# A change to a kernel

A Trainium2 kernel in raw Bass. Each change is traced through the code before it is run; then its result is given, and at the end why.

## The inputs

From the reference program:

~~~python
kernel_name = 'mk_macaron_d4_jaxref_r8_278f67'
~~~

The reference program's inputs, by name, type and shape:

~~~text
L0_attn_x: float32 [1, 2048, 128]
L0_attn_Wq: float32 [128, 1024]
L0_attn_Wk: float32 [128, 256]
L0_attn_Wv: float32 [128, 256]
L0_attn_Wconv: float32 [1536, 4]
L0_attn_Wa: float32 [128, 16]
L0_attn_Walpha: float32 [128, 16]
L0_attn_Wb: float32 [128, 4]
L0_attn_A_log: float32 [16]
L0_attn_dt_bias: float32 [16]
L0_attn_norm_w: float32 [64]
L0_attn_Wo: float32 [1024, 128]
L0_ffn_router_w: float32 [8, 128]
L0_ffn_router_b: float32 [8]
L0_ffn_expert_w: float32 [8, 128, 128]
L0_ffn_expert_b: float32 [8, 128]
L1_attn_W_in: float32 [128, 384]
L1_attn_b_in: float32 [384]
L1_attn_W_out: float32 [128, 128]
L1_attn_b_out: float32 [128]
L1_ffn_rw1: float32 [128, 128]
L1_ffn_rb1: float32 [128]
L1_ffn_rw2: float32 [128, 8]
L1_ffn_rb2: float32 [8]
L1_ffn_we1: float32 [8, 128, 512]
L1_ffn_be1: float32 [8, 512]
L1_ffn_we2: float32 [8, 512, 128]
L1_ffn_be2: float32 [8, 128]
L2_attn_guidance_trajectories: float32 [64, 128]
L2_ffn_router_gate: float32 [8, 128]
L2_ffn_w_gate: float32 [8, 512, 128]
L2_ffn_router_up: float32 [8, 128]
L2_ffn_w_up: float32 [8, 512, 128]
L2_ffn_router_down: float32 [8, 512]
L2_ffn_w_down: float32 [8, 128, 512]
L3_attn_a: float32 [128]
L3_attn_b: float32 [128]
L3_attn_w_out: float32 [128, 128]
L3_attn_b_out: float32 [128]
L3_ffn_router_w: float32 [128, 16]
L3_ffn_wg_r: float32 [16, 128, 32]
L3_ffn_wu_r: float32 [16, 128, 32]
L3_ffn_wd_r: float32 [16, 32, 128]
L3_ffn_wg_s: float32 [2, 128, 64]
L3_ffn_wu_s: float32 [2, 128, 64]
L3_ffn_wd_s: float32 [2, 64, 128]
~~~

## The kernel

This version passes the check below. Parts that the changes do not touch are left out, as marked.

~~~python
import numpy as np
import concourse.bass as bass
from concourse import mybir
from contextlib import ExitStack
F32 = mybir.dt.float32
BF16 = mybir.dt.bfloat16
ACT = mybir.ActivationFunctionType
ALU = mybir.AluOpType
AX = mybir.AxisListType
P = 128
D = 128
T = 2048
TB = 512
NB = T // TB
# ... lines 15 to 20 left out
        self.sem, self.start = sem, LEAD
    def at(self, n):
        return n + (self.start + 1)
# ... lines 24 to 29 left out
        self.bank = [psum[:, b * TB:(b + 1) * TB] for b in range(8)]
# ... lines 31 to 54 left out
class Norm:
    def __init__(self, k, st, xn, left=0, apart=False, variance_bank=1, early=False):
        self.k, self.xn, self.left, self.early = k, xn, left, early
# ... lines 58 to 65 left out
        self.spread = k.counter("ln_spread")
        self.normed = k.counter("ln_normed")
# ... lines 68 to 75 left out
    def pe_centre(self, pe, n):
        if self.early:
            pe.wait_ge(self.copied.sem, self.copied.at(n - 1))
        else:
            pe.wait_ge(self.normed.sem, self.normed.at(n - 1))
        pe.matmul(self.k.bank[0][:, :], self.k.centre[:, :], self.k.x[:, bass.ts(n, TB)],
                  start=True, stop=True).then_inc(self.centred.sem, 1)
    def act_square(self, act, n):
        act.wait_ge(self.centred.sem, self.centred.at(n))
        act.activation(self.square[:, :], self.k.bank[0][:, :], ACT.Square).then_inc(self.squared.sem, 1)
        copy = act.activation(self.here(n) if self.apart is None else self.apart[:, :], self.k.bank[0][:, :], ACT.Copy)
        if self.early:
            copy.then_inc(self.copied.sem, 1)
    def pe_variance(self, pe, n):
        if self.early:
            pe.wait_ge(self.normed.sem, self.normed.at(n - 1))
# ... lines 92 to 96 left out
    def act_deviation(self, act, n):
        act.wait_ge(self.variance.sem, self.variance.at(n))
        act.activation(self.sd[:, :], self.bank1[:, 0:P], ACT.Sqrt,
                       bias=self.k.ln_eps[:, :]).then_inc(self.deviation.sem, 1)
    def dve_invert(self, dve, n):
        dve.wait_ge(self.deviation.sem, self.deviation.at(n))
        dve.reciprocal(self.sd[:, :], self.sd[:, :]).then_inc(self.inverted.sem, 1)
    def pe_spread(self, pe, n):
        pe.wait_ge(self.inverted.sem, self.inverted.at(n))
        for j in range(TPB):
            mm = pe.matmul(self.bank1[:, j * P:(j + 1) * P], self.k.ident[:, 32 * j:32 * j + 1].to_broadcast([P, P]),
                           self.sd[:, :], start=True, stop=True)
        mm.then_inc(self.spread.sem, 1)
    def dve_norm(self, dve, n, scale=None):
        dve.wait_ge(self.spread.sem, self.spread.at(n))
        here = self.here(n) if self.apart is None else self.xn[:, :]
        centred = here if self.apart is None else self.apart[:, :]
        if scale is None:
            last = dve.tensor_tensor(here, self.bank1[:, :], centred, ALU.mult)
        else:
            last = dve.scalar_tensor_tensor(here, self.bank1[:, :], scale, centred, ALU.mult, ALU.mult)
        last.then_inc(self.normed.sem, 1)
class Route:
    def __init__(self, k, st, name, experts, routers, topk, denominator, rows, bias=None):
        self.k, self.E, self.R, self.topk, self.denominator, self.bias = k, experts, routers, topk, denominator, bias
# ... lines 122 to 141 left out
    def act_logits_out(self, act, n):
        act.wait_ge(self.logits.sem, self.logits.at(n))
        src = self.k.bank[1][0:self.W, :]
        if self.bias is None:
            act.activation(self.logT[0:self.W, :], src, ACT.Copy).then_inc(self.logits_out.sem, 1)
        else:
            act.activation(self.logT[0:self.W, :], src, ACT.Identity, bias=self.bias).then_inc(self.logits_out.sem, 1)
    def pe_by_token(self, pe, n):
        pe.wait_ge(self.logits_out.sem, self.logits_out.at(n))
        for j in range(TPB):
            mm = pe.transpose(self.k.bank[1][:, j * P:(j + 1) * P], self.logT[:, j * P:(j + 1) * P],
                              self.k.ident[:, :])
        mm.then_inc(self.by_token.sem, 1)
    def dve_weights(self, dve, n):
        self.dve_choose(dve, n)
        self.dve_weigh(dve, n)
    def by_group(self, t):
        return t[:, :, :].rearrange("p j (r e) -> p (j r) e", e=self.E)
    def dve_choose(self, dve, n):
        k, E, G, W, g = self.k, self.E, self.G, self.W, self.by_group
# ... lines 162 to 191 left out
    def dve_weigh(self, dve, n):
        E, G, W, g = self.E, self.G, self.W, self.by_group
# ... lines 194 to 220 left out
    def act_exp(self, act, n):
        act.wait_ge(self.shifted.sem, self.shifted.at(n))
        act.activation(self.expo[:, :, :], self.shift[:, :, :], ACT.Exp).then_inc(self.exped.sem, 1)
# ... lines 224 to 229 left out
    def act_rows(self, act, n):
        act.wait_ge(self.turned.sem, self.turned.at(n))
        act.activation(self.rows[:, bass.ts(n, TB)], self.k.bank[1][:, 0:TB // 2].bitcast(BF16),
                       ACT.Copy).then_inc(self.rows_ready.sem, 1)
def two_ahead(eng, main, steps, route_step, norm_step):
    for step in range(steps):
        norm_step(0, step)
    for step in range(steps):
# ... lines 238 to 240 left out
        for step in range(steps):
# ... lines 242 to 259 left out
def top1_ffn(k, w, loads=()):
    nc, E = k.nc, 8
    with ExitStack() as s:
        st = lambda name, shape, dt=F32: s.enter_context(nc.sbuf_tensor(k.fresh(name), shape, dt))
        xn = st("xn", [P, T])
        rows = k.rows
        scaled = st("scaled", [P, 2, TB])
        norm = Norm(k, st, xn, variance_bank=5)
        route = Route(k, st, "route", E, 1, 1, "all", rows, bias=w["router_b"])
        spread, scale, used = (k.counter(x) for x in ("spread", "scaled", "expert_used"))
        y_ready, x_done = k.counter("y_ready"), k.counter("x_done")
# ... lines 271 to 274 left out
        def _(pe):
            def logits(n):
                pe.wait_ge(norm.normed.sem, norm.normed.at(n))
                pe.matmul(k.bank[1][0:E, :], w["router"], xn[:, bass.ts(n, TB)],
                          start=True, stop=True).then_inc(route.logits.sem, 1)
# ... lines 280 to 293 left out
            def put_weights(n, e):
                pe.wait_ge(scale.sem, scale.at(n * E + e - 2))
                if e == 0:
                    pe.wait_ge(route.rows_ready.sem, route.rows_ready.at(n))
                pe.matmul(k.bank[2 + e % 2][:, :], k.selector[E][:, e, :], rows[:, bass.ts(n, TB)],
                          start=True, stop=True).then_inc(spread.sem, 1)
            def expert(n, e):
                if e == E:
                    return
                if e == 0:
                    put_weights(n, 0)
                    pe.wait_ge(x_done.sem, x_done.at(n - 1))
                if e < E - 1:
                    put_weights(n, e + 1)
                pe.wait_ge(scale.sem, scale.at(n * E + e))
                pe.matmul(bank_y[:, :], w["expert_w"][:, e, :], scaled[:, e % 2, :],
                          start=(e == 0), stop=False).then_inc(used.sem, 1)
                if e == E - 1:
# ... lines 312 to 314 left out
                    mm.then_inc(y_ready.sem, 1)
# ... lines 316 to 332 left out
        def _(dve):
# ... lines 334 to 343 left out
            def expert(n, e):
                if e == E:
                    return add_to_x(n)
                dve.wait_ge(spread.sem, spread.at(n * E + e))
                dve.wait_ge(used.sem, used.at(n * E + e - 2))
                dve.tensor_tensor(scaled[:, e % 2, :], xn[:, bass.ts(n, TB)], k.bank[2 + e % 2][:, :],
                                  ALU.mult).then_inc(scale.sem, 1)
            def add_to_x(n):
                dve.wait_ge(y_ready.sem, y_ready.at(n))
                xb = k.x[:, bass.ts(n, TB)]
                dve.scalar_tensor_tensor(xb, bank_y[:, :], 0.5, xb, ALU.mult, ALU.add).then_inc(x_done.sem, 1)
# ... lines 355 to 358 left out
def top2_silu_ffn(k, w, loads=()):
    nc, E, C = k.nc, 8, 4
    with ExitStack() as s:
        st = lambda name, shape, dt=F32: s.enter_context(nc.sbuf_tensor(k.fresh(name), shape, dt))
        xn = st("xn", [P, T])
# ... lines 364 to 368 left out
        norm = Norm(k, st, xn)
        route = Route(k, st, "route", E, 1, 2, "chosen", rows, bias=w["rb2"])
        spread, spread_out = k.counter("spread"), k.counter("spread_out")
        r_pre, r_hid = k.counter("router_pre"), k.counter("router_hidden")
        pre, act_done = k.counter("hidden_pre"), k.counter("hidden_done")
        y_ready, x_done = k.counter("y_ready"), k.counter("x_done")
# ... lines 375 to 377 left out
        def _(pe):
            def prepare(n, step):
                if step == 0:
                    norm.pe_centre(pe, n)
                elif step == 1:
                    norm.pe_variance(pe, n)
                elif step == 2:
                    pe.wait_ge(norm.normed.sem, norm.normed.at(n))
                    pe.matmul(k.bank[1][:, :], w["rw1"], xn[:, bass.ts(n, TB)],
                              start=True, stop=True).then_inc(r_pre.sem, 1)
                elif step == 3:
                    pe.wait_ge(r_hid.sem, r_hid.at(n))
                    pe.matmul(k.bank[1][0:E, :], w["rw2"], router_hidden[:, :],
                              start=True, stop=True).then_inc(route.logits.sem, 1)
                elif step == 4:
                    route.pe_by_token(pe, n)
                elif step == 6:
                    route.pe_turn_back(pe, n)
            def first_layer(n, e):
                for c in range(C):
                    i = n * (E * C) + (e * C + c)
                    pe.wait_ge(act_done.sem, act_done.at(i - 2))
                    pe.matmul(k.bank[4 + c % 2][:, :], w["we1"][:, e, c, :], xn[:, bass.ts(n, TB)],
                              start=True, stop=True).then_inc(pre.sem, 1)
            def second_layer(n, e):
                pe.wait_ge(spread_out.sem, spread_out.at(n * E + e - 1))
                if e == 0:
                    pe.wait_ge(route.rows_ready.sem, route.rows_ready.at(n))
                pe.matmul(k.bank[2][:, :], k.selector[E][:, e, :], rows[:, bass.ts(n, TB)],
                          start=True, stop=True).then_inc(spread.sem, 1)
                pe.wait_ge(x_done.sem, x_done.at(n * E + e - 2))
                for c in range(C):
                    pe.wait_ge(act_done.sem, act_done.at(n * (E * C) + (e * C + c)))
                    mm = pe.matmul(k.bank[6 + e % 2][:, :], w["we2"][:, e, c, :], hidden[:, e % 2, c, :],
                                   start=(c == 0), stop=(c == C - 1))
                mm.then_inc(y_ready.sem, 1)
            def expert(n, e, nxt):
# ... lines 415 to 418 left out
                if e == 2 and nxt:
                    norm.pe_spread(pe, n + 1)
                second_layer(n, e)
            for step in range(8):
                if step == 2:
                    norm.pe_spread(pe, 0)
                prepare(0, step)
            with pe.Fori(0, NB - 1) as n:
                for e in range(E):
                    expert(n, e, True)
                    prepare(n + 1, e)
            for e in range(E):
                expert(NB - 1, e, False)
        @block.scalar
        def _(act):
            def prepare(n, step):
                if step == 0:
                    norm.act_square(act, n)
                elif step == 1:
                    norm.act_deviation(act, n)
                elif step == 2:
                    act.wait_ge(r_pre.sem, r_pre.at(n))
                    act.activation(router_hidden[:, :], k.bank[1][:, :], ACT.Silu,
                                   bias=w["rb1"]).then_inc(r_hid.sem, 1)
                elif step == 3:
                    route.act_logits_out(act, n)
                elif step == 5:
                    route.act_exp(act, n)
                elif step == 6:
                    route.act_rows(act, n)
            def hidden_of(n, e):
                act.wait_ge(y_ready.sem, y_ready.at(n * E + e - 2))
                for c in range(C):
                    act.wait_ge(pre.sem, pre.at(n * (E * C) + (e * C + c)))
                    act.activation(hidden[:, e % 2, c, :], k.bank[4 + c % 2][:, :], ACT.Silu,
                                   bias=w["be1"][:, e * C + c:e * C + c + 1]).then_inc(act_done.sem, 1)
            def expert(n, e):
                if e == 0:
                    hidden_of(n, 0)
                if e < E - 1:
                    hidden_of(n, e + 1)
                act.wait_ge(spread.sem, spread.at(n * E + e))
                act.wait_ge(x_done.sem, x_done.at(n * E + e - 2))
                act.activation(weight[:, e % 2, :], k.bank[2][:, :], ACT.Copy).then_inc(spread_out.sem, 1)
            for step in range(8):
                prepare(0, step)
            with act.Fori(0, NB - 1) as n:
                for e in range(E):
                    expert(n, e)
                    prepare(n + 1, e)
            for e in range(E):
                expert(NB - 1, e)
        @block.vector
        def _(dve):
            def prepare(n, step):
                if step == 1:
                    norm.dve_invert(dve, n)
                    norm.dve_norm(dve, n)
                elif step == 5:
                    route.dve_weights(dve, n)
            def expert(n, e):
                xb = k.x[:, bass.ts(n, TB)]
                if e == 0:
                    dve.scalar_tensor_tensor(xb, xn[:, bass.ts(n, TB)], 0.5, xb, ALU.mult, ALU.add)
                dve.drain()
                dve.wait_ge(y_ready.sem, y_ready.at(n * E + e))
                dve.wait_ge(spread_out.sem, spread_out.at(n * E + e))
                dve.scalar_tensor_tensor(weighted[:, :], k.bank[6 + e % 2][:, :], w["be2"][:, e:e + 1],
                                         weight[:, e % 2, :], ALU.add, ALU.mult)
                dve.drain()
                dve.scalar_tensor_tensor(xb, weighted[:, :], 0.5, xb, ALU.mult,
                                         ALU.add).then_inc(x_done.sem, 1)
            for step in range(8):
                prepare(0, step)
            with dve.Fori(0, NB - 1) as n:
                for e in range(E):
                    expert(n, e)
                    prepare(n + 1, e)
            for e in range(E):
                expert(NB - 1, e)
    norm.passed()
    route.passed()
    k.passed({"spread": NB * E, "spread_out": NB * E, "router_pre": NB, "router_hidden": NB,
              "hidden_pre": NB * E * C, "hidden_done": NB * E * C, "y_ready": NB * E, "x_done": NB * E})
def top2_linear_ffn(k, w, loads=()):
    nc, E, C = k.nc, 8, 4
    with ExitStack() as s:
        st = lambda name, shape, dt=F32: s.enter_context(nc.sbuf_tensor(k.fresh(name), shape, dt))
        xn = st("xn", [P, T])
# ... lines 508 to 514 stand in the diff
        norm = Norm(k, st, xn)
        route = Route(k, st, "route", E, 2, 2, "chosen", rows)
        down_route = Route(k, st, "down_route", E, 1, 2, "chosen", down_rows)
        spread, scale = k.counter("spread"), k.counter("scaled")
        gate_ready, up_ready, gate_silu, inter_ready = (
            k.counter(x) for x in ("gate_ready", "up_ready", "gate_silu", "inter_ready"))
        down_spread, down_spread_out = k.counter("down_spread"), k.counter("down_spread_out")
# ... lines 522 to 545 stand in the diff
                if i == 0:
# ... lines 547 to 681 stand in the diff
                dve.drain()
                dve.wait_ge(y_ready.sem, y_ready.at(n * E + e))
                dve.wait_ge(down_spread_out.sem, down_spread_out.at(n * E + e))
# ... lines 685 to 709 stand in the diff
    route.passed()
    down_route.passed()
    k.passed({"spread": NB * 2 * E, "scaled": NB * 2 * E, "gate_ready": NB * C, "up_ready": NB * C,
              "gate_silu": NB * C, "inter_ready": NB * C, "down_spread": NB * E, "down_spread_out": NB * E,
              "y_ready": NB * E, "x_done": NB * E})
def shared_routed_ffn(k, w, loads=()):
    nc, E, C = k.nc, 16, 4
    with ExitStack() as s:
        st = lambda name, shape, dt=F32: s.enter_context(nc.sbuf_tensor(k.fresh(name), shape, dt))
        xn = st("xn", [P, T])
        rows = k.rows
        gated = st("gated", [P, 2, TB])
        product = st("product", [P, TB])
        hidden = st("hidden", [P, 2, TB])
        norm = Norm(k, st, xn, variance_bank=7)
        route = Route(k, st, "wide_route", E, 1, 2, "chosen+1e-9", rows)
        spread = k.counter("spread")
        gate_ready, up_ready, gate_silu, inter_ready = (
            k.counter(x) for x in ("gate_ready", "up_ready", "gate_silu", "inter_ready"))
        used, y_ready, x_done = k.counter("expert_used"), k.counter("y_ready"), k.counter("x_done")
        bank_y = k.bank[3]
        C1 = C + 1
        block = s.enter_context(nc.Block())
        load_meanwhile(k, block, loads)
        @block.tensor
        def _(pe):
            def norm_step(n, step):
                if step == 0:
                    norm.pe_centre(pe, n)
                elif step == 1:
                    norm.pe_variance(pe, n)
                elif step == 3:
                    norm.pe_spread(pe, n)
            def route_step(n, step):
                if step == 0:
                    pe.wait_ge(norm.normed.sem, norm.normed.at(n))
                    pe.matmul(k.bank[1][0:E, :], w["router"], xn[:, bass.ts(n, TB)],
                              start=True, stop=True).then_inc(route.logits.sem, 1)
                elif step == 1:
                    route.pe_by_token(pe, n)
                elif step == 3:
                    route.pe_turn_back(pe, n)
            def gate_up(n, c):
                i = n * C1 + c
                pe.wait_ge(inter_ready.sem, inter_ready.at(i - (1 if c == 0 else 2)))
                pe.matmul(k.bank[4 + c % 2][:, :], w["gate"][:, c, :], xn[:, bass.ts(n, TB)],
                          start=True, stop=True).then_inc(gate_ready.sem, 1)
                pe.wait_ge(inter_ready.sem, inter_ready.at(i - 1))
                if c == 0:
                    pe.wait_ge(route.rows_ready.sem, route.rows_ready.at(n))
                if c < C:
                    pe.matmul(k.bank[2][:, :], k.chunk_selector[:, c, :], rows[:, bass.ts(n, TB)],
                              start=True, stop=True).then_inc(spread.sem, 1)
                pe.matmul(k.bank[6][:, :], w["up"][:, c, :], xn[:, bass.ts(n, TB)],
                          start=True, stop=True).then_inc(up_ready.sem, 1)
            def down(n, c):
                pe.wait_ge(inter_ready.sem, inter_ready.at(n * C1 + c))
                if c == 0:
                    pe.wait_ge(x_done.sem, x_done.at(n - 1))
                mm = pe.matmul(bank_y[:, :], w["down"][:, c, :], hidden[:, c % 2, :],
                               start=(c == 0), stop=(c == C)).then_inc(used.sem, 1)
                return mm
            def chunk(n, c):
                if c == C1:
                    return
                gate_up(n, c)
                if c > 0:
                    down(n, c - 1)
                if c == C:
                    down(n, C)
            two_ahead(pe, chunk, C1, route_step, norm_step)
        @block.scalar
        def _(act):
            def norm_step(n, step):
                if step == 0:
                    norm.act_square(act, n)
                elif step == 1:
                    norm.act_deviation(act, n)
            def route_step(n, step):
                if step == 0:
                    route.act_logits_out(act, n)
                elif step == 2:
                    route.act_exp(act, n)
                elif step == 4:
                    route.act_rows(act, n)
            def chunk(n, c):
# ... lines 796 to 798 left out
                act.wait_ge(gate_ready.sem, gate_ready.at(i))
                act.wait_ge(inter_ready.sem, inter_ready.at(i - (1 if c == 0 else 2)))
                act.activation(gated[:, c % 2, :], k.bank[4 + c % 2][:, :], ACT.Silu).then_inc(gate_silu.sem, 1)
            two_ahead(act, chunk, C1, route_step, norm_step)
        @block.vector
        def _(dve):
            def norm_step(n, step):
                if step == 2:
                    norm.dve_invert(dve, n)
                elif step == 4:
                    norm.dve_norm(dve, n)
            def route_step(n, step):
                if step == 1:
                    route.dve_choose(dve, n)
                elif step == 2:
                    route.dve_weigh(dve, n)
            def chunk(n, c):
# ... lines 816 to 818 left out
                dve.wait_ge(gate_silu.sem, gate_silu.at(i))
                dve.wait_ge(up_ready.sem, up_ready.at(i))
                dve.wait_ge(used.sem, used.at(i - (1 if c == 0 else 2)))
                if c < C:
                    dve.tensor_tensor(product[:, :], gated[:, c % 2, :], k.bank[6][:, :], ALU.mult)
                    dve.drain()
                    dve.wait_ge(spread.sem, spread.at(n * C + c))
                    dve.tensor_tensor(hidden[:, c % 2, :], product[:, :], k.bank[2][:, :],
                                      ALU.mult).then_inc(inter_ready.sem, 1)
                else:
                    dve.tensor_tensor(hidden[:, c % 2, :], gated[:, c % 2, :], k.bank[6][:, :],
                                      ALU.mult).then_inc(inter_ready.sem, 1)
            def add_to_x(n):
                dve.wait_ge(used.sem, used.at(n * C1 + C))
                xb = k.x[:, bass.ts(n, TB)]
                dve.scalar_tensor_tensor(xb, bank_y[:, :], 0.5, xb, ALU.mult, ALU.add).then_inc(x_done.sem, 1)
# ... lines 835 to 839 left out
def scan_attention(k, w):
    nc = k.nc
    with ExitStack() as s:
        st = Carve(k.big_upper)
# ... lines 844 to 846 left out
        norm = Norm(k, st, driven)
        tanh_done, scanned = k.counter("scan_input"), k.counter("scanned")
        y_ready, x_done = k.counter("y_ready"), k.counter("x_done")
        block = s.enter_context(nc.Block())
        @block.tensor
        def _(pe):
            def project(n):
                pe.wait_ge(scanned.sem, scanned.at(n))
                pe.wait_ge(x_done.sem, x_done.at(n - 1))
                pe.matmul(k.bank[2][:, :], w["w_out"], y[:, bass.ds(n * TB + 1, TB)],
                          start=True, stop=True).then_inc(y_ready.sem, 1)
# ... lines 858 to 874 left out
        def _(dve):
# ... lines 876 to 884 left out
            def add_to_x(n):
                dve.wait_ge(y_ready.sem, y_ready.at(n))
                xb = k.x[:, bass.ts(n, TB)]
                dve.scalar_tensor_tensor(xb, k.bank[2][:, :], w["b_out"], xb, ALU.add,
                                         ALU.add).then_inc(x_done.sem, 1)
# ... lines 890 to 898 left out
def window_attention(k, w):
    nc, G = k.nc, 64
    H = WIN
    with ExitStack() as s:
        st = Carve(k.big_upper)
        xn = st("xn", [P, T + 1])
# ... lines 905 to 920 left out
        norm = Norm(k, Carve(k.probs), xn, left=1)
# ... lines 922 to 933 left out
        def _(pe):
            def body(n, nxt):
# ... lines 936 to 960 left out
        def _(act):
# ... lines 962 to 965 left out
            def body(n, nxt):
                act.wait_ge(s_diff.sem, s_diff.at(n + 1))
                act.activation(square[:, :], diff[:, :], ACT.Square).then_inc(s_square.sem, 1)
                act.wait_ge(s_sum.sem, s_sum.at(n))
                act.activation(size[:, :], k.bank[2][:, :], ACT.Sqrt).then_inc(s_size.sem, 1)
                act.drain()
                act.activation(weight[:, bass.ds(n * TB + H, TB)], size[:, :], ACT.Tanh, scale=2.0).then_inc(s_weight.sem, 1)
                act.wait_ge(s_dots.sem, s_dots.at(n))
                act.activation(expo[0:G, :], k.bank[4][0:G, :], ACT.Exp, scale=gscale[:, :]).then_inc(s_exp.sem, 1)
                if nxt:
                    norm.act_square(act, n + 1)
                    norm.act_deviation(act, n + 1)
# ... lines 978 to 983 left out
        def _(dve):
# ... lines 985 to 992 left out
            def body(n, first, nxt):
# ... lines 994 to 1064 left out
def softmax_attention(k, w, scratch):
# ... lines 1066 to 1068 left out
    STEPS = GROUPS * QB
    SCALE = HD ** -0.5
    TILES_OF = KT * GH
    PAIRS_OF = 2 * GH * TPB
# ... lines 1073 to 1076 left out
    with ExitStack() as s:
        st = lambda name, shape, dt=F32: s.enter_context(nc.sbuf_tensor(k.fresh(name), shape, dt))
        xn = k.big_tail[:, 0:T]
# ... lines 1080 to 1089 left out
        norm = Norm(k, early, xn, early=True)
# ... lines 1091 to 1122 left out
        with nc.Block() as block:
# ... lines 1124 to 1257 left out
            def _(pe):
                def prepare(n):
                    pe.wait_ge(norm.normed.sem, norm.normed.at(n))
                    if n + 1 < NB:
                        norm.pe_variance(pe, n + 1)
                    for j in range(2):
                        if j == 1 and n + 2 < NB:
                            norm.pe_centre(pe, n + 2)
                        if j == 1 and n + 1 < NB:
                            norm.pe_spread(pe, n + 1)
                        pe.wait_ge(out.sem, out.at(2 * n + j - 2))
                        pe.matmul(k.bank[2 + j][:, :], w["qk"][:, j, :], xn[:, n * TB:(n + 1) * TB],
                                  start=True, stop=True).then_inc(pre.sem, 1)
                    pe.wait_ge(v_out.sem, v_out.at(n - 1))
                    for t in range(TPB):
                        mm = pe.matmul(k.bank[4][:, t * P:(t + 1) * P], xn[:, n * TB + t * P:n * TB + (t + 1) * P], w["v"],
                                       start=True, stop=True)
                    mm.then_inc(v_pre.sem, 1)
# ... lines 1276 to 1312 left out
                def project(i, before):
                    pe.wait_ge(normalised.sem, normalised.at(i))
                    pe.wait_ge(row_max.sem, row_max.at(before))
                    pe.matmul(k.bank[7][:, :], w["out"][:, i // QB * D:(i // QB + 1) * D], sums[:, i % 2, :],
                              start=True, stop=True).then_inc(y_ready.sem, 1)
# ... lines 1318 to 1331 left out
                for i in range(STEPS):
                    for m in range(TILES_OF):
# ... lines 1334 to 1336 left out
                        more = pair < PAIRS_OF * STEPS
# ... lines 1338 to 1340 left out
                        if h == 2:
                            if kt == PROJECT_AT + 1 and more:
                                if i > 0:
                                    pe.wait_ge(x_done.sem, x_done.at(i - 1))
# ... lines 1345 to 1362 left out
            def _(act):
                def prepare(n):
                    if n + 1 < NB:
                        norm.act_deviation(act, n + 1)
                    for j in range(2):
                        if j == 1 and n + 2 < NB:
                            norm.act_square(act, n + 2)
                        act.wait_ge(pre.sem, pre.at(2 * n + j))
                        act.wait_ge(split.sem, split.at(2 * n + j - 2))
                        act.activation(whole[:, j, :], k.bank[2 + j][:, :], ACT.Identity, bias=w["qk_bias"][:, j:j + 1])
                        if n > 1:
                            act.wait_ge(kept[n % 2].sem, dma(kept[n % 2], STORES * (n // 2)))
                        act.activation(parts[:, n % 2, j, 0, :], k.bank[2 + j][:, :], ACT.Identity,
                                       bias=w["qk_bias"][:, j:j + 1]).then_inc(out.sem, 1)
                    act.wait_ge(v_pre.sem, v_pre.at(n))
                    act.activation(v_all[n // 2][:, n % 2 * TPB:(n % 2 + 1) * TPB, :].rearrange("p t c -> p (t c)"), k.bank[4][:, :],
                                   ACT.Copy).then_inc(v_out.sem, 1)
# ... lines 1380 to 1385 left out
                def exponential(i, m):
# ... lines 1387 to 1390 left out
                    act.activation(probs[:, kt % 2, h, :], k.bank[2 + m % 3][:, :], ACT.Exp, scale=SCALE).then_inc(expd.sem, 1)
                def copy_sums(i):
                    act.wait_ge(summed.sem, summed.at(i * KT + (KT - 1)))
                    act.wait_ge(y_ready.sem, y_ready.at(i - 2))
# ... lines 1395 to 1413 left out
            def _(dve):
# ... lines 1415 to 1423 left out
                def prepare(n):
                    if n + 1 < NB:
                        norm.dve_invert(dve, n + 1)
                    if n > 0:
                        split_operand(n - 1, 1)
                    if n + 1 < NB:
                        norm.dve_norm(dve, n + 1)
                    split_operand(n, 0)
# ... lines 1432 to 1444 left out
                def add_to_x(i):
                    dve.wait_ge(y_ready.sem, y_ready.at(i))
# ... lines 1447 to 1451 left out
                    last.then_inc(x_done.sem, 1)
# ... lines 1453 to 1491 left out
def project_and_convolve(k, w, scratch, by_head):
    nc = k.nc
    TILES, KTILE = 12, 8
    st = Carve(k.big_high)
    xn = st("xn", [P, 3 + TB])
    norm = Norm(k, st, xn[:, 3:], apart=True)
# ... lines 1498 to 1529 left out
    with nc.Block() as block:
        @block.tensor
        def _(pe):
# ... lines 1533 to 1540 left out
            def block_of(n, nxt, prev):
                pe.wait_ge(norm.normed.sem, norm.normed.at(n))
# ... lines 1543 to 1579 left out
        def _(act):
            def copy(n, j):
# ... lines 1582 to 1588 left out
                act.activation(acc[:, s, :], banks[s][:, :], ACT.Copy,
                               scale=w["conv"][:, 4 * j + 3:4 * j + 4]).then_inc(copied.sem, 1)
            def finish(n, j):
# ... lines 1592 to 1600 left out
                act.activation(out[:, j % 4, :], src, ACT.Silu).then_inc(silu.sem, 1)
# ... lines 1602 to 1730 left out
def run_chunks(k, w, scratch, by_head):
# ... lines 1732 to 1734 left out
    st = Carve(k.big_high)
# ... lines 1736 to 1758 left out
     o_turned, oT_ready, y_ready, x_done) = (k.counter(n) for n in names)
# ... lines 1760 to 1771 left out
    with nc.Block() as block:
# ... lines 1773 to 1805 left out
        def _(pe):
# ... lines 1807 to 1821 left out
            def product(c, b, u):
# ... lines 1823 to 1857 left out
            def new_state(c, b, p):
                pe.wait_ge(kd_ready.sem, kd_ready.at(c * 2 + p))
                if p == 0:
                    pe.wait_ge(x_done.sem, x_done.at(c - 2))
# ... lines 1862 to 1868 left out
            def turn_o(c, after_state):
                pe.wait_ge(o_scaled.sem, o_scaled.at(c))
                for p in range(PAIRS):
                    if after_state:
                        pe.wait_ge(state_ready.sem, state_ready.at(c * 2 + (2 + p)))
                    elif p == 0:
                        pe.wait_ge(x_done.sem, x_done.at(c - 1))
# ... lines 1876 to 1879 left out
            def project(c):
# ... lines 1881 to 1883 left out
                mm.then_inc(y_ready.sem, 1)
# ... lines 1885 to 1916 left out
        def _(act):
# ... lines 1918 to 1934 left out
            def oT_copies(c):
                act.wait_ge(y_ready.sem, y_ready.at(c - 1))
                for p in range(PAIRS):
                    act.wait_ge(o_turned.sem, o_turned.at(c * 2 + p))
                    act.activation(flat(oT[:, 4 * p:4 * p + 4, :]), k.bank[7 - p][:, :], ACT.Copy,
                                   scale=w["norm_w"]).then_inc(oT_ready.sem, 1)
# ... lines 1941 to 2001 left out
        def _(dve):
# ... lines 2003 to 2065 left out
            def add_to_x(c):
                dve.wait_ge(y_ready.sem, y_ready.at(c))
                xb = k.x[:, bass.ts(c, CH)]
                dve.tensor_tensor(xb, k.bank[7][:, 0:CH], xb, ALU.add).then_inc(x_done.sem, 1)
# ... lines 2070 to 2224 left out
    where, at = {}, 0
# ... lines 2226 to 2370 left out
~~~

## The check

Each version is built for the chip and then run in the instruction-level simulator with its race detector on. The run must end, and the outputs must be finite and agree with the reference within bounds. A version can fail by a data race, a semaphore race, a deadlock, NaN or inf, wrong values, a read of memory that it has not written, or a refusal by the build. The simulator fills memory that was never written with NaN and refuses most reads of bytes that still belong to an earlier tile.

## Change 1, to the kernel above

~~~diff
--- before.py
+++ after.py
@@ -508,7 +508,7 @@
         rows = k.rows
         down_rows = k.down_rows
         scaled = k.big_scaled
-        gated = st("gated", [P, TB])
+        gated = st("gated", [P, C, TB])
         inter = k.probs[:, :].rearrange("p (b c t) -> p b c t", b=2, c=C)
         weight = st("weight", [P, 2, TB])
         weighted = st("weighted", [P, TB])
@@ -522,24 +522,25 @@
         y_ready, x_done = k.counter("y_ready"), k.counter("x_done")
         block = s.enter_context(nc.Block())
         load_meanwhile(k, block, loads)
-        def parity(n):
-            return n % 2
         @block.tensor
         def _(pe):
             def prepare(n, step):
                 if step == 0:
-                    if not isinstance(n, int) or n > 1:
-                        pe.wait_ge(down_spread_out.sem, down_spread_out.at(n * E - (2 * E + 1)))
+                    if n > 1:
+                        pe.wait_ge(down_spread_out.sem, down_spread_out.at((n - 3) * E + (E - 1)))
                     norm.pe_centre(pe, n)
-                    pe.wait_ge(down_route.rows_ready.sem, down_route.rows_ready.at(n - 2))
+                elif step == 1:
+                    pe.wait_ge(down_route.rows_ready.sem, down_route.rows_ready.at(n - 3))
                     norm.pe_variance(pe, n)
-                elif step == 1:
+                elif step == 2:
+                    norm.pe_spread(pe, n)
+                elif step == 3:
                     pe.wait_ge(norm.normed.sem, norm.normed.at(n))
                     pe.matmul(k.bank[1][0:2 * E, :], w["router_gate_up"], xn[:, bass.ts(n, TB)],
                               start=True, stop=True).then_inc(route.logits.sem, 1)
-                elif step == 2:
+                elif step == 4:
                     route.pe_by_token(pe, n)
-                elif step == 3:
+                elif step == 7:
                     route.pe_turn_back(pe, n)
             def put_weights(n, i):
                 pe.wait_ge(scale.sem, scale.at(n * (2 * E) + i - 2))
@@ -547,135 +548,149 @@
                     pe.wait_ge(route.rows_ready.sem, route.rows_ready.at(n))
                 pe.matmul(k.bank[2 + i % 2][:, :], k.selector[2 * E][:, i, :], rows[:, bass.ts(n, TB)],
                           start=True, stop=True).then_inc(spread.sem, 1)
-            def gate_up(n, prev, nxt, c):
-                pe.wait_ge(scale.sem, scale.at(n * (2 * E) + (2 * E - 1)))
-                pe.wait_ge(inter_ready.sem, inter_ready.at(n * C + c - 2))
-                for e in range(E):
+            def gate(n, h):
+                c = h // 2
+                if h % 2 == 0:
+                    pe.wait_ge(gate_silu.sem, gate_silu.at(n * C + c - 2))
+                for e in range(h % 2 * 4, h % 2 * 4 + 4):
+                    if c == 0:
+                        pe.wait_ge(scale.sem, scale.at(n * (2 * E) + e))
                     mm = pe.matmul(k.bank[4 + c % 2][:, :], w["gate"][:, e, c, :], scaled[:, e, :],
                                    start=(e == 0), stop=(e == E - 1))
-                mm.then_inc(gate_ready.sem, 1)
-                if c == 1 and nxt is not None:
-                    norm.pe_spread(pe, nxt)
-                if c < 2 and prev is not None:
-                    pe.wait_ge(x_done.sem, x_done.at(n * E - E - 1))
-                for e in range(E):
+                    if n == 0 and h == 0 and e < 2 or n == 0 and 0 < 2 * h + e < 6:
+                        put_weights(n, e + 2)
+                if h % 2:
+                    mm.then_inc(gate_ready.sem, 1)
+            def up(n, h):
+                c = h // 2
+                if h % 2 == 0:
+                    pe.wait_ge(inter_ready.sem, inter_ready.at(n * C + c - 2))
+                    if c < 2 and n > 1:
+                        pe.wait_ge(x_done.sem, x_done.at((n - 2) * E + (E - 1)))
+                for e in range(h % 2 * 4, h % 2 * 4 + 4):
+                    if c == 0:
+                        pe.wait_ge(scale.sem, scale.at(n * (2 * E) + (E + e)))
                     mm = pe.matmul(k.bank[6 + c % 2][:, :], w["up"][:, e, c, :], scaled[:, E + e, :],
                                    start=(e == 0), stop=(e == E - 1))
-                mm.then_inc(up_ready.sem, 1)
-            def down(n, e, nxt):
+                if h % 2:
+                    mm.then_inc(up_ready.sem, 1)
+            def down(n, e, during):
                 pe.wait_ge(down_spread_out.sem, down_spread_out.at(n * E + e - 1))
                 if e == 0:
-                    pe.wait_ge(norm.normed.sem, norm.normed.at(nxt if nxt is not None else NB - 1))
+                    pe.wait_ge(norm.normed.sem, norm.normed.at(min(during + 1, NB - 1)))
                     pe.wait_ge(down_route.rows_ready.sem, down_route.rows_ready.at(n))
+                    pe.wait_ge(inter_ready.sem, inter_ready.at(during * C + (C - 1)))
                 pe.matmul(k.bank[0][:, :], k.selector[E][:, e, :], down_rows[:, bass.ts(n, TB)],
                           start=True, stop=True).then_inc(down_spread.sem, 1)
                 pe.wait_ge(x_done.sem, x_done.at(n * E + e - 2))
                 for c in range(C):
                     mm = pe.matmul(k.bank[6 + e % 2][:, :], w["down"][:, e, c, :],
-                                   inter[:, parity(n), c, :], start=(c == 0), stop=(c == C - 1))
+                                   inter[:, n % 2, c, :], start=(c == 0), stop=(c == C - 1))
                 mm.then_inc(y_ready.sem, 1)
-            def down_logits(n):
-                pe.wait_ge(inter_ready.sem, inter_ready.at(n * C + (C - 1)))
-                for c in range(C):
-                    mm = pe.matmul(k.bank[1][0:E, :], w["router_down"][:, c, :], inter[:, parity(n), c, :],
-                                   start=(c == 0), stop=(c == C - 1))
-                mm.then_inc(down_route.logits.sem, 1)
             def down_prepare(n, step):
                 if step == 0:
-                    down_logits(n)
+                    pe.wait_ge(inter_ready.sem, inter_ready.at(n * C + (C - 1)))
+                    pe.wait_ge(route.rows_ready.sem, route.rows_ready.at(min(n + 2, NB - 1)))
+                    pe.wait_ge(down_route.rows_ready.sem, down_route.rows_ready.at(n - 1))
+                    for c in range(C):
+                        mm = pe.matmul(k.bank[1][0:E, :], w["router_down"][:, c, :], inter[:, n % 2, c, :],
+                                       start=(c == 0), stop=(c == C - 1))
+                    mm.then_inc(down_route.logits.sem, 1)
+                elif step == 1:
+                    down_route.pe_by_token(pe, n)
                 elif step == 2:
-                    down_route.pe_by_token(pe, n)
-                elif step == 5:
                     down_route.pe_turn_back(pe, n)
-            def body(n, prev, nxt):
-                for c in range(C):
-                    gate_up(n, prev, nxt, c)
-                    if nxt is not None:
-                        prepare(nxt, c)
-                if nxt is not None:
-                    pe.wait_ge(route.rows_ready.sem, route.rows_ready.at(nxt))
-                for e in range(E):
-                    if e in (0, 2, 5):
-                        down_prepare(n, e)
-                    if prev is not None:
-                        down(prev, e, nxt)
-                    if nxt is not None:
-                        put_weights(nxt, 2 * e)
-                        put_weights(nxt, 2 * e + 1)
-            for step in range(4):
-                if step == 1:
-                    norm.pe_spread(pe, 0)
+            for step in (0, 1, 2, 3, 4, 7):
                 prepare(0, step)
-            for i in range(2 * E):
-                put_weights(0, i)
-            body(0, None, 1)
-            with pe.Fori(1, NB - 1) as n:
-                body(n, n - 1, n + 1)
-            body(NB - 1, NB - 2, None)
+            put_weights(0, 0)
+            put_weights(0, 1)
+            for n in range(NB):
+                for h in range(2 * C):
+                    gate(n, h)
+                    if n > 0:
+                        put_weights(n, E + h)
+                    elif h > 1:
+                        put_weights(n, E + h - 2)
+                        if h > 5:
+                            put_weights(n, E + h)
+                    if n + 1 < NB:
+                        prepare(n + 1, h)
+                for h in range(2 * C):
+                    up(n, h)
+                    if n + 1 < NB:
+                        put_weights(n + 1, h)
+                    if n > 0 and h in (1, 3, 6):
+                        down_prepare(n - 1, (1, 3, 6).index(h))
+                if n > 0:
+                    for e in range(E):
+                        if n == NB - 1 and e in (0, 2, 5):
+                            down_prepare(n, (0, 2, 5).index(e))
+                        down(n - 1, e, n)
             for e in range(E):
-                down(NB - 1, e, None)
+                down(NB - 1, e, NB - 1)
         @block.scalar
         def _(act):
-            def prepare(n, step):
-                if step == 0:
-                    norm.act_square(act, n)
-                    norm.act_deviation(act, n)
-                elif step == 1:
-                    route.act_logits_out(act, n)
-                elif step == 2:
-                    route.act_exp(act, n)
-                elif step == 3:
-                    route.act_rows(act, n)
-            def gate_up(n, c):
+            def gate(n, c):
                 act.wait_ge(gate_ready.sem, gate_ready.at(n * C + c))
-                act.wait_ge(inter_ready.sem, inter_ready.at(n * C + c - 1))
-                act.activation(gated[:, :], k.bank[4 + c % 2][:, :], ACT.Silu).then_inc(gate_silu.sem, 1)
+                act.wait_ge(inter_ready.sem, inter_ready.at(n * C + c - C))
+                act.activation(gated[:, c, :], k.bank[4 + c % 2][:, :], ACT.Silu).then_inc(gate_silu.sem, 1)
             def down(n, e):
                 act.wait_ge(down_spread.sem, down_spread.at(n * E + e))
                 act.wait_ge(x_done.sem, x_done.at(n * E + e - 2))
                 act.activation(weight[:, e % 2, :], k.bank[0][:, :], ACT.Copy).then_inc(down_spread_out.sem, 1)
-            def body(n, prev, nxt):
-                for c in range(C):
-                    gate_up(n, c)
-                    if nxt is not None:
-                        prepare(nxt, c)
-                for e in range(E):
-                    if e == 0:
-                        down_route.act_logits_out(act, n)
-                    elif e == 3:
-                        down_route.act_exp(act, n)
-                    elif e == 5:
-                        down_route.act_rows(act, n)
-                    if prev is not None:
-                        down(prev, e)
-            for step in range(4):
-                prepare(0, step)
-            body(0, None, 1)
-            with act.Fori(1, NB - 1) as n:
-                body(n, n - 1, n + 1)
-            body(NB - 1, NB - 2, None)
+            def down_prepare(n, step):
+                if step == 0:
+                    down_route.act_logits_out(act, n)
+                elif step == 1:
+                    down_route.act_exp(act, n)
+                elif step == 2:
+                    down_route.act_rows(act, n)
+            norm.act_square(act, 0)
+            norm.act_deviation(act, 0)
+            route.act_logits_out(act, 0)
+            route.act_exp(act, 0)
+            route.act_rows(act, 0)
+            for n in range(NB):
+                more = n + 1 < NB
+                if more:
+                    norm.act_square(act, n + 1)
+                gate(n, 0)
+                if more:
+                    norm.act_deviation(act, n + 1)
+                gate(n, 1)
+                if more:
+                    route.act_logits_out(act, n + 1)
+                gate(n, 2)
+                if more:
+                    route.act_exp(act, n + 1)
+                gate(n, 3)
+                if more:
+                    route.act_rows(act, n + 1)
+                if n > 0:
+                    for step in range(3):
+                        down_prepare(n - 1, step)
+                    for e in range(E):
+                        if n == NB - 1 and e in (0, 3, 5):
+                            down_prepare(n, (0, 3, 5).index(e))
+                        down(n - 1, e)
             for e in range(E):
                 down(NB - 1, e)
         @block.vector
         def _(dve):
-            def prepare(n, step):
-                if step == 0:
-                    norm.dve_invert(dve, n)
-                    norm.dve_norm(dve, n)
-                elif step == 2:
-                    route.dve_weights(dve, n)
-            def scale_inputs(n, these):
-                dve.wait_ge(up_ready.sem, up_ready.at(n * C - 1))
-                for i in these:
-                    dve.wait_ge(spread.sem, spread.at(n * (2 * E) + i))
-                    dve.tensor_tensor(scaled[:, i, :], xn[:, bass.ts(n, TB)], k.bank[2 + i % 2][:, :],
-                                      ALU.mult).then_inc(scale.sem, 1)
-            def gate_up(n, prev, c):
+            def scale_input(n, i):
+                if i < E:
+                    dve.wait_ge(gate_ready.sem, gate_ready.at(n * C - 1))
+                else:
+                    dve.wait_ge(up_ready.sem, up_ready.at(n * C - 1))
+                dve.wait_ge(spread.sem, spread.at(n * (2 * E) + i))
+                dve.tensor_tensor(scaled[:, i, :], xn[:, bass.ts(n, TB)], k.bank[2 + i % 2][:, :],
+                                  ALU.mult).then_inc(scale.sem, 1)
+            def product(n, c):
                 dve.wait_ge(gate_silu.sem, gate_silu.at(n * C + c))
                 dve.wait_ge(up_ready.sem, up_ready.at(n * C + c))
-                if prev is not None:
-                    dve.wait_ge(y_ready.sem, y_ready.at(n * E - E - 1))
-                dve.tensor_tensor(inter[:, parity(n), c, :], gated[:, :], k.bank[6 + c % 2][:, :],
+                if c == 0 and n > 1:
+                    dve.wait_ge(y_ready.sem, y_ready.at((n - 2) * E + (E - 1)))
+                dve.tensor_tensor(inter[:, n % 2, c, :], gated[:, c, :], k.bank[6 + c % 2][:, :],
                                   ALU.mult).then_inc(inter_ready.sem, 1)
             def down(n, e):
                 xb = k.x[:, bass.ts(n, TB)]
@@ -685,25 +700,42 @@
                 dve.tensor_tensor(weighted[:, :], k.bank[6 + e % 2][:, :], weight[:, e % 2, :], ALU.mult)
                 dve.drain()
                 dve.scalar_tensor_tensor(xb, weighted[:, :], 0.5, xb, ALU.mult, ALU.add).then_inc(x_done.sem, 1)
-            def body(n, prev, nxt):
-                for c in range(C):
-                    gate_up(n, prev, c)
-                    if nxt is not None:
-                        prepare(nxt, c)
-                for e in range(E):
-                    if e == 3:
-                        down_route.dve_weights(dve, n)
-                    if prev is not None:
-                        down(prev, e)
-                    if nxt is not None:
-                        scale_inputs(nxt, (2 * e, 2 * e + 1))
-            for step in range(4):
-                prepare(0, step)
-            scale_inputs(0, range(2 * E))
-            body(0, None, 1)
-            with dve.Fori(1, NB - 1) as n:
-                body(n, n - 1, n + 1)
-            body(NB - 1, NB - 2, None)
+            norm.dve_invert(dve, 0)
+            norm.dve_norm(dve, 0)
+            route.dve_weights(dve, 0)
+            for i in range(E):
+                scale_input(0, i)
+            for n in range(NB):
+                for h in range(2 * C):
+                    if n > 0:
+                        scale_input(n, E + h)
+                    elif h > 1:
+                        scale_input(n, E + h - 2)
+                        if h > 5:
+                            scale_input(n, E + h)
+                    if n + 1 < NB:
+                        if h == 1:
+                            norm.dve_invert(dve, n + 1)
+                        elif h == 2:
+                            norm.dve_norm(dve, n + 1)
+                        elif h == 4:
+                            route.dve_choose(dve, n + 1)
+                        elif h == 5:
+                            route.dve_weigh(dve, n + 1)
+                for h in range(2 * C):
+                    if n + 1 < NB:
+                        scale_input(n + 1, h)
+                    if h % 2:
+                        product(n, h // 2)
+                    if n > 0 and h == 3:
+                        down_route.dve_choose(dve, n - 1)
+                    elif n > 0 and h == 5:
+                        down_route.dve_weigh(dve, n - 1)
+                if n > 0:
+                    for e in range(E):
+                        if n == NB - 1 and e == 3:
+                            down_route.dve_weights(dve, n)
+                        down(n - 1, e)
             for e in range(E):
                 down(NB - 1, e)
     norm.passed()
~~~

### Trace

1. Hunks in order.
 - `gated` goes from `[P, TB]` to `[P, C, TB]` in SBUF.
 - `parity` is removed.
 - PE `prepare` is re-stepped 0, 1, 2, 3, 4, 7 (banks 0 and 1). `norm.pe_spread` moves in as step 2.
 - PE `gate_up` is split into `gate(n, h)` (banks 4/5) and `up(n, h)` (banks 6/7). Each has half steps of four experts, with a `scale` wait per expert when `c == 0`.
 - `gate` gains embedded `put_weights(n, e + 2)` calls (banks 2/3, `spread`).
 - `down` and `down_prepare` change their waits. The `Fori` becomes `range(NB)`.
 - ACT: `gate(n, c)` writes `gated[:, c, :]`, and the order is unrolled.
 - DVE: `scale_input`, `product` and the order are unrolled, with `dve_choose`/`dve_weigh` split.

2. Counters. `at(n)` is `n + (self.start + 1)`, so with start as base, `at(n)` means n+1 increments in this layer. E = 8, C = 4, TB = 512, NB = 2048/512 = 4. New negative arguments appear: `inter_ready.at(n * C + c - C)` reaches at(-4), and `rows_ready.at(n - 3)` reaches at(-3). These need LEAD at 3 or more to be non-negative; the value of LEAD is in left-out lines, so nothing is concluded from it. A low wait that is not negative would only be met sooner.

3. Removed waits around `scaled`. The old `scale_inputs` waited on `up_ready.at(n * C - 1)` for all 16 slices. The new one waits on `gate_ready.at(n * C - 1)` for i < 8 and on `up_ready` otherwise. Is slice i < 8 free once all gates of n-1 are done? `scaled[:, e, :]` for e < 8 is read only by `w["gate"]` matmuls, and `gate_ready` is incremented on the last of each c. Matmuls complete in program order by the Trainium skill's tensor engine page, so that increment covers the earlier seven. Closed by `if h % 2: mm.then_inc(gate_ready.sem, 1)`.

4. PE prologue for n = 0. `for step in (0, 1, 2, 3, 4, 7): prepare(0, step)` runs centre, variance, spread, router matmul, by_token and turn_back. ACT runs `act_square`, `act_deviation`, `act_logits_out`, `act_exp`, `act_rows` for 0. DVE runs `dve_invert`, `dve_norm`, `route.dve_weights`. Every PE step finds its partner in the same order. Then `put_weights(0, 0)` and `put_weights(0, 1)` give `spread` two increments; their waits are `scale.at(-2)`, `scale.at(-1)` and `rows_ready.at(0)`. The prologue completes.

5. DVE after the prologue: `for i in range(E): scale_input(0, i)` runs i = 0..7 in order. Each waits on `spread.at(i)`, that is i+1 spreads, then increments `scale`. The first two complete; `scale` is 2.

6. PE `gate(0, 0)`: c = 0, e runs over `range(0, 4)`. The embedded condition is `n == 0 and h == 0 and e < 2 or n == 0 and 0 < 2 * h + e < 6`.
 - e = 0: waits for scale 1; first clause true, so `put_weights(0, 2)` (waits `scale.at(0)`, met). Spread 3.
 - e = 1: first clause true, `put_weights(0, 3)`. Spread 4.
 - e = 2: 2*0+2 = 2, true, `put_weights(0, 4)` after `scale.at(2)`. Spread 5.
 - e = 3: 3, true, `put_weights(0, 5)` after `scale.at(3)`. Spread 6.
 DVE can now reach i = 5, so `scale` can reach 6.

7. Between h = 0 and h = 1: `if n > 0` is false and `elif h > 1` is false, so no weights are put. `prepare(1, 0)` runs `norm.pe_centre(pe, 1)`; its `n > 1` wait is skipped, and it waits on `normed.at(0)`, which is met. Bank 0 has no `down_spread` matmul yet at this point in this layer.

8. PE `gate(0, 1)`: c = 0, e runs over `range(4, 8)`.
 - e = 4: waits `scale.at(4)` (5 increments), met. Condition: h == 0 is false; 2*1+4 = 6, and 6 < 6 is false. No put.
 - e = 5: waits `scale.at(5)` (6 increments), met. 2*1+5 = 7, false. No put.
 - e = 6: waits `scale.at(6)`, 7 increments.
 Question: who supplies spread 7? Puts so far are 0, 1, 2, 3, 4, 5, which is six.

9. Search for another source of the seventh spread before this wait. On PE, the later puts of n = 0 are `put_weights(n, E + h - 2)` for h > 1, `put_weights(n, E + h)` for h > 5, and at h = 2 the embedded clause (2*2+0 = 4 and 2*2+1 = 5 are both below 6) gives `put_weights(0, 2)` and `put_weights(0, 3)` a second time. All of these follow `gate(0, 1)` in PE program order. No other engine increments `spread`; it is `then_inc` on the selector matmul only. DVE sits at `scale_input(0, 6)` on `spread.at(6)`, needing 7, with 6 present. The only increment of `scale` is in `scale_input`.

10. Cycle: PE waits for the seventh `scale`, DVE for the seventh `spread`, and the matmul that would give it is behind PE's wait. ACT is at `gate(0, 0)` waiting on `gate_ready.at(0)`, which comes after e = 7 of the same half step (after at most `act_square(1)`). Nothing is free to move. The total of n = 0 puts is still 2 + 4 + 2 + 6 + 2 = 16, matching `"spread": NB * 2 * E`; indices 6 and 7 are simply never put and 2 and 3 are put twice, so the count closes while the order does not.

11. Remaining places, briefly.
 - `gated[:, c, :]`: `product` reads it after `gate_silu.at(n * C + c)`, and ACT rewrites it after `inter_ready.at(n * C + c - C)`. Ordered.
 - Bank 4 + c % 2: PE rewrites it after `gate_silu.at(n * C + c - 2)`. Ordered.
 - Bank 6 + c % 2 against the old `down`: `x_done.at((n - 2) * E + (E - 1))` covers n > 1; for n = 1 no `down` has run before `up(1, 0)`, so nothing is needed.
 - `gated` growth is 6 KiB per partition; the total cannot be formed from the printed lines.

12. Weighing. The stall in `gate(0, 1)` at e = 6 is certain on every schedule and comes in the first block of this layer, before any `up` or `down` is reached. No unordered access was found ahead of it. A build refusal over space cannot be ruled out from the printed lines but has no line supporting it. The forecast is a deadlock between PE and DVE over `scale` and `spread`.

Verdict before the run: it deadlocks (chance of passing: 3 in 100).

### Result

The version deadlocked.

~~~text
DeadlockException: Deadlock detected!
simulate(): machine quiescent with 14 timeline(s) still parked — deadlock:
  Core 0: PE waits for DVE, DVE waits for PE.
  The program has branches, so an instruction said to be still to come may never run.
  Core 0: PE is stuck at I-16177 (Matmult, kernel.py:558): scaled (Sem134) is 74 and must be >= 75. DVE I-17302 (TensorTensor, kernel.py:686) would add 1, but DVE is stuck at it; 121 more instructions would add to it.
  Core 0: DVE is stuck at I-17302 (TensorTensor, kernel.py:686): spread (Sem132) is 138 and must be >= 139. PE I-16189 (Matmult, kernel.py:549) would add 1, but comes 8 instructions after I-16177, where PE is stuck; 145 more instructions would add to it.
  Core 0: PL is stuck at I-18056 (EventSemaphore, just before kernel.py:960): barrier_Pool_Activation_PE_DVE_SP_gather (Sem96) is 1 and must be >= 4. SP I-18549 (Drain, just before kernel.py:257) would add 1, but comes 1 instruction after I-18054, where SP is stuck; 26 more instructions would add to it.
  Core 0: SP is stuck at I-18054 (EventSemaphore, just after kernel.py:257): barrier_Pool_Activation_PE_DVE_SP_release (Sem97) is 0 and must be >= 1. PL I-18057 (EventSemaphore, just before kernel.py:960) would add 4, but comes 1 instruction after I-18056, where PL is stuck; 6 
~~~

## Trying a fix

Steps 8 to 10 found it: `scaled` 74 of 75 is the missing seventh scale, `spread` 138 of 139 the missing seventh put. A second slip remains: the `h > 5` order 12, 14, 13, 15 disagrees with index-based waits, so put 15 may overwrite bank 3 while slice 13 is read.

~~~diff
--- before.py
+++ after.py
@@ -558,5 +558,5 @@
                     mm = pe.matmul(k.bank[4 + c % 2][:, :], w["gate"][:, e, c, :], scaled[:, e, :],
                                    start=(e == 0), stop=(e == E - 1))
-                    if n == 0 and h == 0 and e < 2 or n == 0 and 0 < 2 * h + e < 6:
+                    if n == 0 and h < 2 and e < 6:
                         put_weights(n, e + 2)
                 if h % 2:
@@ -612,5 +612,6 @@
                     elif h > 1:
                         put_weights(n, E + h - 2)
-                        if h > 5:
+                        if h > 6:
+                            put_weights(n, E + h - 1)
                             put_weights(n, E + h)
                     if n + 1 < NB:
@@ -712,5 +713,6 @@
                     elif h > 1:
                         scale_input(n, E + h - 2)
-                        if h > 5:
+                        if h > 6:
+                            scale_input(n, E + h - 1)
                             scale_input(n, E + h)
                     if n + 1 < NB:
~~~

The first block now puts 0 and 1 before the loop, 2 to 7 behind `e` = 0 to 5, 8 to 12 at `h` = 2 to 6, and 13, 14, 15 at `h` = 7. PE and DVE share this ascending order, so each count names its slice and the total stays 16. Each put waits only for the scale two indices before it. What remains is the left-out code of `Norm` and `Route`. Chance of passing: 88 in 100.

The patched version passed the check.

The run confirms that the three hunks together pass; the patched version was not run on a chip. They cure the deadlock by issuing 6 and 7 in place of the second 2 and 3. The two hunks that put 13 before 14 were not run alone, so the race they remove is read from the code. Put 14 and its scaling move from `h` = 6 to 7. The forecast's "Each put waits only for the scale two indices before it" is false for put 0, which also waits for `rows_ready.at(n)`.

## Why change 1 failed

The rule comes from the code: a wait of PE on `scale` is met only if the put behind each increment it needs is issued before that wait in PE's own order. `if n == 0 and h < 2 and e < 6` supplies this. Before change 1, all 16 puts preceded the first gate.

A chip would hang too: the Trainium skill's page on debugging hangs names an unsatisfiable set of semaphore waits as a cause.

The trace in hindsight. The forecast was right. Step 8 decided it, with step 6's count of six puts; step 9 closed the cycle, and step 10's total of 16 holds when recounted. The result settles step 12's doubt over space: the build went through. Step 2 left LEAD open, as its line is left out.

The trace left one thing unexamined: `put_weights(n, E + h - 2)` followed by `put_weights(n, E + h)` gives the order 12, 14, 13, 15 on PE, and DVE scales in that order too. With only the first slip mended, `scale.at(13)` would be met once slice 14 is scaled and before slice 13 is, so put 15 could rewrite bank 3 early. The patched version restores the ascending order; the old order was not run with the first slip mended.

To carry over. When a producer loop is interleaved into its consumer's loop, list which index each trip's condition actually issues, and check that the producer trip each counted wait depends on is issued earlier on that queue; a correct total does not show it.
